# A change to a kernel

A Trainium2 kernel in raw Bass. Each change is traced through the code before it is run; then its result is given, and at the end why.

## The inputs

From the reference program:

~~~python
kernel_name = 'mk_seq_preln_d1_jaxref_r8_e7e0e7'
~~~

The reference program's inputs, by name, type and shape:

~~~text
L0_attn_x: float32 [8, 512, 128]
L0_attn_Wq: float32 [128, 1024]
L0_attn_bq: float32 [1024]
L0_attn_Wkv: float32 [128, 2048]
L0_attn_bkv: float32 [2048]
L0_attn_Wo: float32 [1024, 128]
L0_attn_bo: float32 [128]
L0_ffn_w1s: float32 [128, 512]
L0_ffn_w2s: float32 [128, 512]
L0_ffn_w3s: float32 [512, 128]
L0_ffn_W1: float32 [8, 128, 512]
L0_ffn_W2: float32 [8, 128, 512]
L0_ffn_W3: float32 [8, 512, 128]
L0_ffn_Wg: float32 [128, 8]
~~~

## The kernel

This version passes the check below. Parts that the changes do not touch are left out, as marked.

~~~python
from contextlib import ExitStack
import concourse.bass as bass
from concourse import mybir
F32 = mybir.dt.float32
F32R = mybir.dt.float32r
BF16 = mybir.dt.bfloat16
F16 = mybir.dt.float16
U32 = mybir.dt.uint32
I32 = mybir.dt.int32
ALU = mybir.AluOpType
ACT = mybir.ActivationFunctionType
AX_X = mybir.AxisListType.X
P = 128
BATCH, SEQ, EMB = 8, 512, 128
HEADS, DHEAD = 16, 64
HALF = DHEAD // 2
GROUP = P // HALF
GROUPS = HEADS // GROUP
QT = SEQ // P
UNITS = [[(0, 0), (1, 0), (1, 1)], [(2, k) for k in range(3)], [(3, k) for k in range(4)]]
NU = len(UNITS)
STEPS = GROUP * NU
BSTEPS = GROUPS * STEPS
GW = GROUP * DHEAD
TILES = BATCH * QT
EPS = 1e-5
EXPERTS, INTER = 8, 512
TOKENS = BATCH * SEQ
ROW = EMB + 1
NOBODY = TOKENS
RTILES = TILES + EXPERTS - 1
SLOTS = RTILES * P
CHUNK = INTER // P
RING = 8
AHEAD = 2
NEG = -1e30
# ... lines 37 to 49 stand in the diff
CHUNKS_PER_BATCH = sum(len(chunks_of(i)) for i in range(GROUPS))
assert CHUNKS_PER_BATCH % 2 == 0
def chunk_at(b, hg, kind, last=False):
    n = chunks_before(hg, kind, last)
    return FIRST_CHUNKS + CHUNKS_PER_BATCH * b + n, (FIRST_CHUNKS + n) % 2
def first_chunk(m):
    return m, m % 2
def end_chunk(i):
    m, bank = chunk_at(BATCH - 1, GROUPS - 1, WO, True)
    return m + 1 + i, (bank + 1 + i) % 2
def attention(nc, ctx, x, wqk, wv, wo, bqk, bv, bo, tables, x_res, xn2, logits, xt2_all, zeros_to, consts):
    def sb(name, shape, dt):
        return ctx.enter_context(nc.sbuf_tensor(name, shape, dt))
# ... lines 63 to 69 stand in the diff
    wv_lo = sb("wv_lo", [P, NG, GW], F16)
    wo_hi = sb("wo_hi", [P, 2 * NG, EMB], F16)
    wo_lo = sb("wo_lo", [P, 2 * NG, EMB], F16)
    wo_raw = xn2[:, :, :].rearrange("p t r -> p (t r)")[:, 0:2 * NG * EMB].rearrange("p (g m) -> p g m", m=EMB)
    rope = sb("rope", [P, 2, 2, 2, SEQ], F32)
    bqk_s = sb("bqk_s", [P, NG, 4], F32)
    bv_s = sb("bv_s", [P, 2 * NG], F32)
    bo_s = sb("bo_s", [P, 1], F32)
    ident = consts["ident"]
    ident_b = sb("ident_b", [P, P], BF16)
    causal = sb("causal", [P, P], BF16)
    zero_row = sb("zero_row", [P, ROW], F32)
    bias_col = sb("bias_col", [P, 1], F32)
    acc = sb("acc", [P, SEQ], F32)
    stats = sb("stats", [P, QT, 6], F32)
    mv = sb("mv", [P, QT, 2], F32)
    veps = sb("veps", [P, QT], F32)
    mhalf = sb("mhalf", [P, QT], F32)
    wait_pad = sb("wait_pad", [P, 1], F32)
    rstd = sb("rstd", [P, QT], F32)
    xn = sb("xn", [P, QT, EMB], F32)
    stats2 = sb("stats2", [P, QT, 6], F32)
    mv2 = sb("mv2", [P, QT, 2], F32)
    veps2 = sb("veps2", [P, QT], F32)
    rstd2 = sb("rstd2", [P, QT], F32)
    xn2_t = sb("xn2_t", [P, QT, EMB], F32)
    xt2 = sb("xt2", [P, SEQ], F32)
    wg_s = sb("wg_s", [P, EXPERTS], F32)
    xt_hi = sb("xt_hi", [P, 2, SEQ], F16)
    xt_lo = sb("xt_lo", [P, 2, SEQ], F16)
    k_half = sb("k_half", [P, 2, SEQ], F32)
# ... lines 101 to 109 stand in the diff
    up = sb("up", [P, 2], I32)
    down = sb("down", [P, 2], I32)
    rope_down = sb("rope_down", [P, 1], F32)
    o_up = sb("o_up", [P, 1], F32)
    o_down = sb("o_down", [P, 1], F32)
    w_up, wo_up = (up[:, i:i + 1].bitcast(F32) for i in range(2))
    w_down, wo_down = (down[:, i:i + 1].bitcast(F32) for i in range(2))
    w_pieces = ((wqk_hi, wqk_lo, 0, 1), (wv_hi, wv_lo, 0, 1), (wqk_hi, wqk_lo, 1, 2), (wqk_hi, wqk_lo, 2, NG), (wv_hi, wv_lo, 1, NG))
    def w_piece(k):
        hi, lo, g0, g1 = w_pieces[k]
        first, wide = (0, 4 * P) if hi is wqk_hi else (NG * 4 * P, GW)
        flat = (lambda t: t[:, g0:g1, :, :].rearrange("p g k m -> p (g k m)")) if hi is wqk_hi else (
            lambda t: t[:, g0:g1, :].rearrange("p g m -> p (g m)"))
        return flat(hi), flat(lo), w_raw[:, first + g0 * wide:first + g1 * wide]
    probs = [sb(f"probs{u}", [P, len(UNITS[u]) * P], F32) for u in range(NU)]
    pt_hi = [sb(f"pt_hi{u}", [P, len(UNITS[u]), P], F16) for u in range(NU)]
    pt_lo = [sb(f"pt_lo{u}", [P, len(UNITS[u]), P], F16) for u in range(NU)]
    negmax = sb("negmax", [P, 2, QT, GROUP], F32)
    rowsum = sb("rowsum", [P, 2, QT, GROUP], F32)
    recip = sb("recip", [P, QT, GROUP], F32)
    o_sb = sb("o_sb", [P, QT, GW], F32)
    ot_hi = sb("ot_hi", [P, 2, QT, P], F16)
    ot_lo = sb("ot_lo", [P, 2, QT, P], F16)
    with ExitStack() as pctx:
        ps_s = pctx.enter_context(nc.psum_tensor("ps_s", [P, 2, 512], F32))
        ps_pt = pctx.enter_context(nc.psum_tensor("ps_pt", [P, 2, 512], F32))
        ps_o = pctx.enter_context(nc.psum_tensor("ps_o", [P, 2, 2, GW], F32))
        ps_m = pctx.enter_context(nc.psum_tensor("ps_m", [P, 2, 512], F32))
        in_qkv = sem("in_qkv")
        in_rope = sem("in_rope")
        in_w = sem("in_w")
        in_next = sem("in_next")
        in_x0 = sem("in_x0")
        in_x = sem("in_x")
# ... lines 144 to 146 left out
        wsplit = sem("wsplit")
# ... lines 148 to 151 left out
        chunk = sem("chunk")
# ... lines 153 to 162 left out
        qmul = sem("qmul")
        qad = sem("qad")
        qam = sem("qam")
        radd = sem("radd")
        rhi = sem("rhi")
        rlo = sem("rlo")
        stacked = [sem(f"stacked{h}") for h in range(GROUP)]
        wsum = sem("wsum")
# ... lines 171 to 190 left out
        otd = sem("otd")
# ... lines 192 to 194 left out
        added = sem("added")
        resd = sem("resd")
        block = pctx.enter_context(nc.Block())
        def tiles_of(u):
            blocks = UNITS[u]
            return [(i, slice(P * min(n for n, b in enumerate(blocks) if b[0] == i),
                              P * (1 + max(n for n, b in enumerate(blocks) if b[0] == i))))
                    for i in sorted({b[0] for b in blocks})]
        def place(j):
            return j % NU, (j % STEPS) // NU, (j // STEPS) % 2
        @block.sync
        def _(sp):
            xr = x.rearrange("b (t p) e -> p (b t) e", p=P)
            sp.dma_start(x_res[:, QT:2 * QT, :], xr[:, 0:QT, :]).then_inc(in_x0, 16)
            sp.dma_start(w_raw[:, 0:4 * NG * P], wqk).then_inc(in_qkv, 16)
            sp.dma_start(w_raw[:, 4 * NG * P:4 * NG * P + NG * GW], wv).then_inc(in_qkv, 16)
            sp.dma_start(ident[:, :], tables["ident"]).then_inc(in_qkv, 16)
            sp.dma_start(bqk_s[:, :, :], bqk).then_inc(in_qkv, 16)
            sp.dma_start(rope[:, :, :, :, :], tables["rope"]).then_inc(in_rope, 16)
            for dst, src in ((wo_raw.rearrange("p g m -> p (g m)"), wo), (bv_s[:, :], bv),
                             (bo_s[:, :], bo.rearrange("(e o) -> e o", o=1)), (ident_b[:, :], tables["ident_b"]),
                             (causal[:, :], tables["causal"]), (wg_s[:, :], tables["wg"])):
                sp.dma_start(dst, src).then_inc(in_w, 16)
            next_consts = [name for name in consts if name != "ident"]
            for name in next_consts:
                sp.dma_start(consts[name][:, :], tables[name]).then_inc(in_next, 16)
            sp.dma_start(x_res[:, 2 * QT:, :], xr[:, QT:, :]).then_inc(in_x, 16)
            def stack_head(G, h):
                used = STEPS * (G - 1) + NU * (h + 1)
                if not isinstance(G, int):
                    used = sp.snap(used)
                if h == 0:
                    sp.wait_ge(rlo, 2 * G + 2)
# ... lines 228 to 234 stand in the diff
                    back = bass.AP(tensor=src.tensor, offset=src.offset + 3 * SEQ,
                                   ap=[list(src.ap[0]), [-SEQ, 3], [1, SEQ]])
                    sp.dma_start(low, back).then_inc(stacked[h], 16)
            def save_xn2(b):
                dst = xn2[:, bass.ds(b * QT, QT), 0:EMB] if isinstance(b, int) else xn2_slot(b)
                x_off = b * (P * SEQ) if isinstance(b, int) else sp.snap(b * (P * SEQ))
                sp.wait_ge(ln2, 13 * b + 13)
                sp.dma_start(dst, xn2_t[:, :, :]).then_inc(xn2_saved, 16)
                x_dst = bass.AP(tensor=xt2_all.tensor, offset=x_off, ap=[[SEQ, P], [1, SEQ]])
                sp.wait_ge(xt2d, b + 1)
                sp.dma_start(x_dst, xt2[:, :]).then_inc(xt2_saved, 16)
            def xn2_slot(b):
                full = xn2[:, 0:QT, 0:EMB]
                return bass.AP(tensor=full.tensor, offset=sp.snap(b * (QT * ROW)), ap=[list(a) for a in full.ap])
            def batch(b, last):
                for hg in range(NG - 1 if last else NG):
                    for h in range(GROUP):
                        stack_head(NG * b + hg + 1, h)
                    if hg == 1:
                        save_xn2(b)
            sp.sem_inc(xn2_saved, 16)
            sp.sem_inc(xt2_saved, 16)
            for h in range(GROUP):
                stack_head(0, h)
            sp.wait_ge(const, 7)
            sp.dma_start(zeros_to, zero_row[:, :].rearrange("p (o r) -> p o r", o=1).broadcast_to([P, SLOTS // P, ROW])).then_inc(filled, 16)
            for b in range(BATCH):
                batch(b, b == BATCH - 1)
            save_xn2(BATCH)
            for sm, v in ((xn2_saved, 16 * (BATCH + 2)), (xt2_saved, 16 * (BATCH + 2)), (filled, 16),
                          (in_next, 16 * len(next_consts))):
                sp.wait_ge(sm, v)
        @block.gpsimd
        def _(pool):
# ... lines 269 to 287 left out
                pool.wait_ge(ln2, 13 * b + 9)
                nc.gpsimd.tensor_tensor(rstd2[:, :], veps2[:, :], mhalf[:, :], ALU.pow).then_inc(ln2_rstd, 1)
            def normalised(out, slot, mv, rstd, ln, ln_rstd, n):
                pool.wait_ge(ln_rstd, n + 1)
                xs = x_res[:, bass.ds(slot * QT, QT), :]
                by_row = lambda a: a.unsqueeze(2).broadcast_to([P, QT, EMB])
                nc.gpsimd.tensor_tensor(out[:, :, :], xs, by_row(mv[:, :, 0]), ALU.subtract).then_inc(ln, 2)
                pool.wait_ge(ln, 13 * n + 11)
                nc.gpsimd.tensor_tensor(out[:, :, :], out[:, :, :], by_row(rstd[:, :]), ALU.mult).then_inc(ln, 2)
            def norm_rows(n):
                rstd_of(n)
                pool.wait_ge(xt_h, n)
                normalised(xn, n + 1, mv, rstd, ln, ln_rstd, n)
            def norm2_rows(b):
                rstd2_of(b)
                pool.wait_ge(xn2_saved, 16 * b + 16)
                pool.wait_ge(xt2_saved, 16 * b + 16)
                normalised(xn2_t, b, mv2, rstd2, ln2, ln2_rstd, b)
            def k_products(G):
                for ab in range(2):
                    pool.wait_ge(kbd, 2 * G + ab + 1)
                    nc.gpsimd.tensor_tensor(prod[:, 0, ab, :, :], k_half[:, ab:ab + 1, :].broadcast_to([P, 2, SEQ]),
                                            rope[:, 0, ab, :, :], ALU.mult).then_inc(kmul, 1)
            def q_first(G):
                pool.wait_ge(qad, G - 1)
                pool.wait_ge(radd, 2 * G)
                nc.gpsimd.tensor_tensor(prod[:, 1, 0, :, :], qa_half[:, :].unsqueeze(1).broadcast_to([P, 2, SEQ]),
                                        rope[:, 1, 0, :, :], ALU.mult).then_inc(qam, 1)
            def rotate(G, kq):
                if kq:
                    pool.wait_ge(qam, G)
                pool.wait_ge(qmul if kq else kmul, G + 3 if kq else 2 * G + 2)
                pool.wait_ge(rlo, 2 * (G - 1) + kq + 1)
                nc.gpsimd.tensor_tensor(rot[:, kq, :, :], prod[:, kq, 0, :, :], prod[:, kq, 1, :, :],
# ... lines 322 to 345 stand in the diff
                    norm2_rows(norm2)
# ... lines 347 to 354 stand in the diff
                        group_work(NG * b + hg + 1, b + 1 if hg == 0 and not last else None,
                                   b if hg == 1 else None, not (last and hg == NG - 2))
            rstd_of(0)
            pool.wait_ge(roped, 2)
# ... lines 359 to 364 stand in the diff
        @block.scalar
        def _(act):
# ... lines 367 to 373 stand in the diff
            def xt_high(b, at):
                m, bank = at
                act.wait_ge(chunk, m + 1)
                nc.scalar.copy(xt_hi[:, b % 2, :], ps_m[:, bank, :]).then_inc(xt_h, 1)
            def xt2_copy(b, at):
                m, bank = at
                act.wait_ge(chunk, m + 1)
                act.wait_ge(xt2_saved, 16 * b + 16)
# ... lines 382 to 388 stand in the diff
                if not first:
                    act.wait_ge(kmul, 2 * (G - 1) + ab + 1)
                nc.scalar.activation(k_half[:, ab, :], ps_m[:, bank, :], ACT.Identity, bias=bqk_s[:, hg, ab:ab + 1]).then_inc(kbd, 1)
            def q_bias(G, hg, at):
                m, bank = at
                act.wait_ge(chunk, m + 1)
                act.wait_ge(qam, G - 1)
                nc.scalar.activation(qa_half[:, :], ps_m[:, bank, :], ACT.Identity, bias=bqk_s[:, hg, QA:QA + 1]).then_inc(qad, 1)
            def v_first(G, c, par, at, first):
                m, bank = at
                act.wait_ge(chunk, m + 1)
                if not first:
                    act.wait_ge(pvd, STEPS * (G - 1) + 3)
                nc.scalar.activation(v_parts[:, par, 0, 2 * c:2 * c + 2, :].rearrange("p t d -> p (t d)"), ps_m[:, bank, :],
                                     ACT.Copy, scale=V_DOWN).then_inc(v1, 1)
            def exp(n, j):
                u, h, par = place(j)
                act.wait_ge(maxed, n + 1)
                act.wait_ge(turned, n + 1)
                for i, cols in tiles_of(u):
                    last = nc.scalar.activation(probs[u][:, cols], ps_s[:, j % 2, cols], ACT.Exp, bias=negmax[:, par, i, h:h + 1],
                                                accum_out=rowsum[:, par, i, h:h + 1])
                last.then_inc(expd, 1)
            def pt_high(n, j):
                u = j % NU
                act.wait_ge(turned, n + 4)
                act.wait_ge(pvd, n + 1)
                nc.scalar.copy(pt_hi[u][:, :, :].rearrange("p k q -> p (k q)"),
                               ps_pt[:, j % 2, 0:len(UNITS[u]) * P]).then_inc(pthi, 1)
            def ot_copy(c, at):
                m, bank = at
                act.wait_ge(chunk, m + 1)
                nc.scalar.copy(ot_hi[:, :, 2 * c:2 * c + 2, :].rearrange("p f t q -> p f (t q)"),
                               ps_m[:, bank, :].rearrange("p (f q) -> p f q", f=2)).then_inc(otd, 1)
            def batch(b, last):
                for hg in range(NG):
                    tail = last and hg == NG - 1
                    G = NG * b + hg + 1
                    for t in range(STEPS):
                        j = STEPS * hg + t
                        if not (last and j + 2 >= BSTEPS):
                            exp(BSTEPS * b + j + 2, j + 2)
                        if not (last and j + 1 >= BSTEPS):
                            pt_high(BSTEPS * b + j + 1, j + 1)
                        for c in range(2):
                            if t == SLOT_OF[(OT0, OT1)[c]]:
                                ot_copy(c, chunk_at(b, hg, OT0 + c, last))
                        if not tail:
                            for c in range(2):
# ... lines 438 to 451 stand in the diff
                w_high(k)
            act.wait_ge(in_rope, 16)
            nc.scalar.activation(rope[:, 0, :, :, :], rope[:, 0, :, :, :], ACT.Copy, scale=rope_down[:, :]).then_inc(roped, 1)
            act.wait_ge(scaled, 2)
            for ab in range(2):
                k_bias(0, ab, 0, first_chunk(1 + ab), True)
            w_high(2)
            for c in range(2):
                v_first(0, c, 0, first_chunk(5 + c), True)
            act.wait_ge(in_w, 96)
            nc.scalar.activation(probs[2][:, :].bitcast(BF16).rearrange("p (g m) -> p g m", m=EMB), wo_raw, ACT.Square,
                                 accum_out=w_sum[:, 1:2]).then_inc(wosum, 1)
            high(0, 0)
            for ab in range(2):
                k_bias(1, ab, 1, first_chunk(8 + ab), False)
            high(0, 1)
            for k in range(3, len(w_pieces)):
                w_high(k)
            act.wait_ge(woscaled, 1)
            nc.scalar.activation(wo_hi[:, :, :], wo_raw, ACT.Copy, scale=wo_up).then_inc(woh, 1)
            exp(0, 0)
            exp(1, 1)
            pt_high(0, 0)
            for b in range(BATCH):
                batch(b, b == BATCH - 1)
            for c in range(2):
                ot_copy(c, end_chunk(c))
            xt2_copy(BATCH, end_chunk(4))
        @block.vector
        def _(dve):
            dve.sem_inc(ptlo, 2)
            dve.sem_inc(normed, 1)
            dve.sem_inc(added, 1)
# ... lines 485 to 509 left out
            def xt_low(b, bank):
                dve.wait_ge(xt_h, b + 1)
                nc.vector.tensor_tensor(xt_lo[:, b % 2, :], ps_m[:, bank, :], xt_hi[:, b % 2, :], ALU.subtract).then_inc(xt_l, 1)
            def q_products(G, ab, hg, at, first):
                m, bank = at
                dve.wait_ge(chunk, m + 1)
                if not first:
                    dve.wait_ge(radd, 2 * G)
                nc.vector.scalar_tensor_tensor(
                    out=prod[:, 1, ab, :, :], in0=ps_m[:, bank, :].rearrange("p (o s) -> p o s", o=1).broadcast_to([P, 2, SEQ]),
                    scalar=bqk_s[:, hg, QA + ab:QA + ab + 1], in1=rope[:, 1, ab, :, :],
                    op0=ALU.add, op1=ALU.mult).then_inc(qmul, 1)
            def scales(k, norm, done, ready):
                dve.wait_ge(done, 1)
                n = [expo[:, k, i:i + 1] for i in range(6)]
                steps = ((n[0], norm.bitcast(I32), 23, None, ALU.arith_shift_right, None),
# ... lines 526 to 530 left out
                for i, (out, src, x, y, op, then) in enumerate(steps):
                    if i:
                        dve.wait_ge(ready, min(i, 4))
                    kinds = {} if then is None else {"op1": then}
                    nc.vector.tensor_scalar(out, src, x, y, op, **kinds).then_inc(ready, 1)
# ... lines 536 to 539 left out
            def w_low(k):
                hi, lo, raw = w_piece(k)
                dve.wait_ge(wsplit_hi, k + 1)
                nc.vector.scalar_tensor_tensor(out=lo, in0=raw, scalar=w_up, in1=hi, op0=ALU.mult, op1=ALU.subtract).then_inc(wsplit, 1)
# ... lines 544 to 569 left out
                    ALU.mult).then_inc(normed, 1)
            def ot_low(G, c, at):
                m, bank = at
                dve.wait_ge(otd, 2 * G + c + 1)
                hi = ot_hi[:, :, 2 * c:2 * c + 2, :].rearrange("p f t q -> p f (t q)")
                nc.vector.tensor_tensor(ot_lo[:, :, 2 * c:2 * c + 2, :].rearrange("p f t q -> p f (t q)"),
                                        ps_m[:, bank, :].rearrange("p (f q) -> p f q", f=2), hi, ALU.subtract).then_inc(otl, 1)
            def accumulate(hg, ordinal, at):
                m, bank = at
                dve.wait_ge(chunk, m + 1)
                if hg == 0:
                    nc.vector.tensor_scalar(acc[:, :], ps_m[:, bank, :], bias_col[:, :], None, ALU.add).then_inc(added, 1)
                else:
                    dve.wait_ge(added, ordinal + 1)
                    nc.vector.tensor_tensor(acc[:, :], ps_m[:, bank, :], acc[:, :], ALU.add).then_inc(added, 1)
            def residual(slot, at):
                m, bank = at
                dve.wait_ge(chunk, m + 1)
                xs = x_res[:, bass.ds(slot * QT, QT), :].rearrange("p t e -> p (t e)")
                nc.vector.scalar_tensor_tensor(out=xs, in0=ps_m[:, bank, :], scalar=o_down[:, :], in1=xs, op0=ALU.mult,
                                               op1=ALU.add).then_inc(resd, 1)
            def batch(b, last):
                for hg in range(NG):
                    tail = last and hg == NG - 1
                    g = NG * b + hg
                    for t in range(STEPS):
                        j = STEPS * hg + t
                        if t == STEPS - 1:
                            normalise(g, 0)
                        if not (last and j + 3 >= BSTEPS):
                            rowmax(BSTEPS * b + j + 3, j + 3)
                        if t == 0:
                            normalise(g - 1, 1)
# ... lines 603 to 609 stand in the diff
                                    v_low(g + 1, c, (hg + 1) % 2, chunk_at(b, hg, (V01, V23)[c], last)[1])
                        for c in range(2):
                            if t == SLOT_OF[OT0 + c]:
                                ot_low(g, c, chunk_at(b, hg, OT0 + c, last))
# ... lines 614 to 620 stand in the diff
                            if t == 4:
                                dve.wait_ge(resd, b + 1)
                                nc.vector.memset(wait_pad[:, :], 0.0)
                                ln_stats(b, b, stats2, mv2, ln2)
                        if hg == 2 and t == SLOT_OF[LG]:
# ... lines 626 to 633 stand in the diff
            ln_apply(1, 0, xn, mv, rstd, ln, ln_rstd)
            scales(0, ps_m[:, 1, 0:1], wnorm, scaling)
            nc.vector.tensor_scalar(rope_down[:, :], w_down, 1.0 / X_UP, None, ALU.mult).then_inc(scaled, 1)
            w_low(0)
            xt_low(0, 0)
            bqk_flat = bqk_s[:, :, :].rearrange("p g k -> p (g k)")
            nc.vector.tensor_scalar(bqk_flat, bqk_flat, w_up, X_UP, ALU.mult, ALU.mult).then_inc(scaled, 1)
            w_low(1)
            dve.wait_ge(in_rope, 16)
            dve.wait_ge(scaled, 1)
            rope_q = rope[:, 1, :, :, :].rearrange("p a h s -> p (a h s)")
            nc.vector.tensor_scalar(rope_q, rope_q, rope_down[:, :], None, ALU.mult).then_inc(roped, 1)
            dve.wait_ge(roped, 2)
            for ab in range(2):
                q_products(0, ab, 0, first_chunk(3 + ab), True)
            w_low(2)
            for c in range(2):
                v_low(0, c, 0, first_chunk(5 + c)[1])
            for kq in range(2):
                dve.wait_ge(qmul if kq else kmul, 2)
                nc.vector.tensor_tensor(rot[:, kq, :, :], prod[:, kq, 0, :, :], prod[:, kq, 1, :, :], ALU.add).then_inc(radd, 1)
# ... lines 655 to 661 stand in the diff
                w_low(k)
            scales(1, ps_s[:, 1, 0:1], wonorm, woscaling)
            nc.vector.tensor_scalar(o_up[:, :], w_up, wo_up, X_UP * V_DOWN, ALU.mult, ALU.mult).then_inc(woscaled, 1)
            nc.vector.tensor_scalar(o_down[:, :], w_down, wo_down, 1.0 / (X_UP * V_DOWN), ALU.mult, ALU.mult).then_inc(woscaled, 1)
            dve.wait_ge(woscaled, 2)
            dve.wait_ge(bsum, 1)
            nc.vector.scalar_tensor_tensor(out=bias_col[:, :], in0=ps_s[:, 0, 0:1], scalar=bo_s[:, :], in1=o_up[:, :],
                                           op0=ALU.add, op1=ALU.mult).then_inc(biased, 1)
            dve.wait_ge(woh, 1)
            nc.vector.scalar_tensor_tensor(out=wo_lo[:, :, :], in0=wo_raw, scalar=wo_up, in1=wo_hi[:, :, :],
                                           op0=ALU.mult, op1=ALU.subtract).then_inc(wol, 1)
            for n in range(3):
                rowmax(n, n)
            pt_low(0, 0)
            dve.wait_ge(in_x, 16)
            for b in range(BATCH):
                batch(b, b == BATCH - 1)
            normalise(NG * BATCH - 1, 1)
            for c in range(2):
                ot_low(NG * BATCH, c, end_chunk(c))
            accumulate(NG - 1, NG * BATCH, end_chunk(2))
            residual(BATCH, end_chunk(3))
            dve.wait_ge(resd, BATCH + 1)
            ln_stats(BATCH, BATCH, stats2, mv2, ln2)
            ln_veps(BATCH, mv2, veps2, ln2, 1.0)
            dve.wait_ge(xn2_saved, 16 * BATCH + 16)
            ln_apply(BATCH, BATCH, xn2_t, mv2, rstd2, ln2, ln2_rstd)
            take_logits(BATCH, end_chunk(5))
        @block.tensor
        def _(pe):
            pe.sem_inc(turned, 3)
            pe.sem_inc(pvd, 3)
            def split3(out, a_hi, a_lo, b_hi, b_lo, start=True, stop=True):
                nc.tensor.matmul(out, a_hi, b_hi, start=start, stop=False)
                nc.tensor.matmul(out, a_hi, b_lo, start=False, stop=False)
                return nc.tensor.matmul(out, a_lo, b_hi, start=False, stop=stop)
            def bank_read(kind, g, hg, b, last):
                order = [(i, k) for i in range(NG) for k in chunks_of(i, last)]
                at = order.index((hg, kind))
# ... lines 701 to 706 left out
                if before in (KA, KB):
                    pe.wait_ge(kbd, 2 * (g + 2) + 1 + before - KA)
                elif before == QA:
                    pe.wait_ge(qad, g + 1)
                elif before == QB:
                    pe.wait_ge(qmul, g + 4)
                elif before in (OT0, OT1):
                    pe.wait_ge(otl, 2 * g + 1 + before - OT0)
                elif before in (V01, V23):
                    pe.wait_ge(v2, 2 * (g + 1) + 1 + before - V01)
                elif before == WO:
                    pe.wait_ge(added, g + 2)
                elif before == BACK:
                    pe.wait_ge(resd, b + 1)
                elif before == LNT:
                    pe.wait_ge(xt_l, b + 2)
                elif before == LN2:
                    pe.wait_ge(xt2d, b + 1)
                elif before == LG:
                    pe.wait_ge(lgd, b + 1)
            def project_qk(kind, hg, bank, x):
                split3(ps_m[:, bank, :], wqk_hi[:, hg, kind, :], wqk_lo[:, hg, kind, :], xt_hi[:, x, :], xt_lo[:, x, :]).then_inc(chunk, 1)
            def project_v(c, hg, bank, x):
                for u in range(2):
                    t = 2 * c + u
                    last = split3(ps_m[:, bank, u * GW:(u + 1) * GW], xt_hi[:, x, t * P:(t + 1) * P], xt_lo[:, x, t * P:(t + 1) * P],
                                  wv_hi[:, hg, :], wv_lo[:, hg, :])
                last.then_inc(chunk, 1)
            def project(kind, G, bank):
                hg, x = G % NG, G // NG % 2
                if kind <= QB:
                    project_qk(kind, hg, bank, x)
                else:
                    project_v(0 if kind == V01 else 1, hg, bank, x)
# ... lines 741 to 766 left out
            def scores(n, j, g):
                u, h, _ = place(j)
                if u == 0:
                    pe.wait_ge(stacked[h], 64 * (g + 1))
# ... lines 771 to 788 left out
            def values(n, j, g):
# ... lines 790 to 795 left out
                for blk, (i, k) in enumerate(UNITS[u]):
                    out = ps_o[:, i // 2, i % 2, h * DHEAD:(h + 1) * DHEAD]
                    for pt, parts in ((pt_hi[u], (0, 1)), (pt_lo[u], (0,))):
                        for v in parts:
                            last = nc.tensor.matmul(out, pt[:, blk, :], v_parts[:, par, v, k, h * DHEAD:(h + 1) * DHEAD],
                                                    start=(k == 0 and pt is pt_hi[u] and v == 0),
                                                    stop=(k == i and pt is pt_lo[u]))
                last.then_inc(pvd, 1)
            def issue(kind, g, hg, b, bank):
                if kind in (KA, KB, QA):
                    if hg == 2:
                        pe.wait_ge(xt_l, b + 2)
                    project(kind, g + 2, bank)
                elif kind in (QB, V01, V23):
                    project(kind, g + 1, bank)
                elif kind in (OT0, OT1):
                    turn_o(kind - OT0, 2 * g + kind - OT0 + 1, bank)
                elif kind == BACK:
                    pe.wait_ge(added, g + 1)
                    turn_back(bank)
                elif kind == LNT:
                    turn_x(b + 1, xn, ln, bank)
                elif kind == LN2:
                    turn_x(b, xn2_t, ln2, bank)
                elif kind == LG:
                    router(b, bank)
            def batch(b, last):
                for hg in range(NG):
                    g = NG * b + hg
                    for t in range(STEPS):
# ... lines 826 to 831 left out
                        wo_bank = chunk_at(b, hg, WO, last)[1]
                        if t == SLOT_OF[WO]:
                            out_project((hg + NG - 1) % NG, 1, wo_bank).then_inc(chunk, 1)
                        for kind in chunks_of(hg, last):
                            if t == SLOT_OF[kind] and kind != WO:
                                bank_read(kind, g, hg, b, last)
                                issue(kind, g, hg, b, chunk_at(b, hg, kind, last)[1])
                        if t == SLOT_OF[WO] - 1:
                            bank_read(WO, g, hg, b, last)
# ... lines 841 to 846 left out
            pe.wait_ge(wsum, 1)
            nc.tensor.matmul(ps_m[:, 1, 0:1], ones_f[:, :], w_sum[:, 0:1], start=True, stop=True).then_inc(wnorm, 1)
            pe.wait_ge(wsplit, 1)
            pe.wait_ge(xt_l, 1)
            project(KA, 0, 1)
            for m, (kind, hg, read, value) in enumerate((
                    (KB, 0, xt_l, 1), (QA, 0, kbd, 1), (QB, 0, kbd, 2), (V01, 0, qmul, 1),
                    (V23, 0, qmul, 2), (QA, 1, v2, 1), (KA, 1, v2, 2), (KB, 1, qmul, 3))):
                if kind == V01:
                    pe.wait_ge(wsplit, 2)
                if kind == QA and hg == 1:
                    pe.wait_ge(wsplit, 3)
                pe.wait_ge(read, value)
                project(kind, hg, m % 2)
# ... lines 861 to 865 left out
            nc.tensor.matmul(ps_s[:, 1, 0:1], ones_f[:, :], w_sum[:, 1:2], start=True, stop=True).then_inc(wonorm, 1)
            pe.wait_ge(wsplit, len(w_pieces))
# ... lines 868 to 887 left out
def mixture(nc, ctx, x_res, xn2, logits, xt2_all, routed, base, w_shared, w_experts, consts, out):
    def sb(name, shape, dt):
        return ctx.enter_context(nc.sbuf_tensor(name, shape, dt))
# ... lines 891 to 893 left out
    WALL = 3 * INTER
# ... lines 895 to 897 left out
    w_raw = sb("w_raw", [P, 2, WALL], F32)
# ... lines 899 to 916 left out
    xt_raw = sb("xt_raw", [P, 2, SEQ], F32)
    xt_hi = sb("fxt_hi", [P, 2, SEQ], F32R)
    xt_lo = sb("fxt_lo", [P, 2, SEQ], F32R)
# ... lines 920 to 980 left out
    def _(sp):
        for v in range(2):
# ... lines 983 to 985 left out
            sp.dma_start(w_raw[:, v, :], w_experts[v]).then_inc(in_w[v], 16)
# ... lines 987 to 990 left out
        def pair(k, last):
            for v in range(2):
                b = 2 * k + v
                if not last:
                    e_off = (b + 2) * (P * WALL)
                    x_off = (b + 3) * (P * SEQ)
                    sp.wait_ge(sxl, b + 1)
                    sp.dma_start(xt_raw[:, v, :], bass.AP(tensor=xt2_all.tensor, offset=x_off, ap=[[SEQ, P], [1, SEQ]])
                                 ).then_inc(in_x[v], 16)
                    sp.wait_ge(wlo, b + 1)
                    sp.dma_start(w_raw[:, v, :], bass.AP(tensor=w_experts.tensor, offset=e_off, ap=[[WALL, P], [1, WALL]])
                                 ).then_inc(in_w[v], 16)
            for v in range(2):
                b = 2 * k + v
                dst, src = base[bass.ds(b * SEQ, SEQ), :], x_res[:, bass.ds((b + 1) * QT, QT), :]
# ... lines 1006 to 1009 left out
                sp.dma_start(dst, src).then_inc(based, 16)
# ... lines 1011 to 1027 left out
    def _(pool):
        nc.gpsimd.memset(yt[:, 1, :], 0.0).then_inc(zero, 1)
        pool.wait_ge(slotted, 2)
        for b in range(BATCH):
# ... lines 1032 to 1036 left out
            for first in range(0, WALL, PIECE):
                part = slice(first, first + PIECE)
                ins = nc.gpsimd.tensor_tensor(we_lo[:, b, part], w_raw[:, b % 2, part], we_hi[:, b, part].bitcast(F32), ALU.subtract)
# ... lines 1040 to 1068 left out
    def _(act):
        act.sem_inc(sye, 2)
        act.wait_ge(in_ws, 16)
        nc.scalar.copy(ws_hi[:, :], ws_raw[:, :]).then_inc(wshi, 1)
        def x_high(k, v):
            act.wait_ge(in_x[v], 16 * k + 16)
            nc.scalar.copy(xt_hi[:, v, :], xt_raw[:, v, :]).then_inc(sxh, 1)
# ... lines 1076 to 1079 left out
        def h_high(s, p):
            act.wait_ge(shm, s + 3)
            act.wait_ge(syc, s + 1)
            nc.scalar.copy(ht_hi[:, p, :], hid[:, p, :]).then_inc(shh, 1)
        def w_high(k, v):
            act.wait_ge(in_w[v], 16 * k + 16)
            e = 2 * k + v
            nc.scalar.copy(we_hi[:, bass.ds(e, 1), :].rearrange("p o w -> p (o w)"), w_raw[:, v, :]).then_inc(whi, 1)
        def y_copy(b, v):
            act.wait_ge(syc, CHUNK * b + CHUNK + 2)
            act.wait_ge(syt, b + 1)
            nc.scalar.copy(yt[:, v, :], ps_y[:, v, :]).then_inc(sye, 1)
# ... lines 1092 to 1111 left out
        def row_high(j, v):
            act.wait_ge(rxt, j + 1)
            nc.scalar.copy(rxt_hi[:, v % 2, :], ps_x[:, 0:P]).then_inc(rxh, 1)
# ... lines 1115 to 1118 left out
        def turned_high(j, v):
            act.wait_ge(rht, j + 1)
            nc.scalar.copy(ht_hi[:, v % 2, :], ps_t[:, :]).then_inc(rhh, 1)
# ... lines 1122 to 1138 left out
    def _(dve):
# ... lines 1140 to 1171 left out
        src, d = 0, 1
        while d < T:
            V.tensor_copy(cum[1 - src][:, :, 0:d], cum[src][:, :, 0:d])
            link(V.tensor_tensor(cum[1 - src][:, :, d:], cum[src][:, :, d:], cum[src][:, :, 0:T - d], ALU.add))
            src, d = 1 - src, 2 * d
        link(V.tensor_tensor(excl[:, :, :], counts, cum[src][:, :, :], ALU.subtract))
        link(V.tensor_scalar(count_i[:, :], cum[src][:, :, T - 1], float(P - 1), None, ALU.add))
# ... lines 1179 to 1371 left out
def build(nc, t, out):
    dram = lambda name, shape: nc.dram_tensor(name, shape, F32, kind="Internal").ap()
    routed = dram("routed", [SLOTS, ROW])
    base = dram("base", [TOKENS, EMB])
    xt2_all = dram("xt2_all", [BATCH + 1, P, SEQ])
    with ExitStack() as ctx:
        sb = lambda name, shape, dt: ctx.enter_context(nc.sbuf_tensor(name, shape, dt))
# ... lines 1379 to 1390 left out
def kernel(**inputs):
# ... lines 1392 to 1397 left out
    def halves(w):
        w = w.reshape(w.shape[0], GROUPS, GROUP, 2, HALF)
        return w.transpose(0, 1, 3, 2, 4).reshape(w.shape[0], GROUPS, 2, P)
    wq, wkv = a["L0_attn_Wq"], a["L0_attn_Wkv"]
    wqk = np.concatenate([halves(wkv[:, :H * D]), halves(wq)], axis=2).reshape(P, -1)
    bqk = np.concatenate([halves(a["L0_attn_bkv"][None, :H * D]), halves(a["L0_attn_bq"][None])], axis=2)
    inv = (np.float32(1.0) / np.float32(10000.0) ** (np.arange(0, D, 2, dtype=np.float32) / np.float32(D))).astype(np.float32)
    ang = np.arange(SEQ, dtype=np.float32)[:, None] * inv[None, :]
# ... lines 1406 to 1431 left out
    t = {k: nc.dram_tensor(k + "_dram", v.shape, _mybir.dt.from_np(v.dtype), kind="ExternalInput").ap() for k, v in arrays.items()}
    out = nc.dram_tensor("out_dram", a["L0_attn_x"].shape, F32, kind="ExternalOutput").ap()
# ... lines 1434 to 1436 left out
~~~

## The check

Each version is built for the chip and then run in the instruction-level simulator with its race detector on. The run must end, and the outputs must be finite and agree with the reference within bounds. A version can fail by a data race, a semaphore race, a deadlock, NaN or inf, wrong values, a read of memory that it has not written, or a refusal by the build. The simulator fills memory that was never written with NaN and refuses most reads of bytes that still belong to an earlier tile. The race detector takes semaphore waits and drains, with what follows from them, as order. Queue order serves between TensorE's matmuls and transposes, except in the row-tile case below; on another engine it does not order a compute instruction's write after an earlier compute instruction's read, whatever the distance. It also counts as data races, when nothing orders them, two engines on one PSUM bank and 32-partition quadrant, reads included; two matmuls from different row tiles of one tiling mode into one bank and quadrant; and two Pool instructions in which different Q7 cores both read or both write the same 16 partitions, the cores being counted from each operand's start partition. A wait on an engine's compute instruction covers its earlier compute instructions. Most reads of SBUF or PSUM bytes last written under another tensor's name are refused, padding included.

## Change 1, to the kernel above

~~~diff
--- before.py
+++ after.py
@@ -37,13 +37,13 @@
 X_UP = 2.0 ** 12
 V_DOWN = 2.0 ** -16
 KA, KB, QA, QB, OT0, OT1, V01, V23, WO, BACK, LNT, LN2, LG = range(13)
-SLOT_OF = {QB: 0, OT0: 1, OT1: 2, LNT: 3, BACK: 3, QA: 4, KA: 5, KB: 6, WO: 8, V01: 9, V23: 10, LN2: 11, LG: 11}
+SLOT_OF = {QB: 0, OT0: 1, OT1: 2, BACK: 3, LNT: 7, QA: 4, KA: 5, KB: 6, WO: 8, V01: 9, V23: 10, LN2: 11, LG: 11}
 FIRST_CHUNKS = 10
 def chunks_of(hg, last=False):
     kinds = [OT0, OT1, WO]
     kinds += [] if last and hg == GROUPS - 1 else [QB, V01, V23]
     kinds += [] if last and hg >= GROUPS - 2 else [KA, KB, QA]
-    kinds += {1: [BACK, LN2], 2: [LG] if last else [LG, LNT]}.get(hg, [])
+    kinds += {1: [BACK, LN2] if last else [BACK, LN2, LNT], 2: [LG]}.get(hg, [])
     return sorted(kinds, key=lambda k: (SLOT_OF[k], -k))
 def chunks_before(hg, kind, last=False):
     return sum(len(chunks_of(i, last)) for i in range(hg)) + chunks_of(hg, last).index(kind)
@@ -63,7 +63,6 @@
     def sem(name):
         return ctx.enter_context(nc.semaphore(name))
     NG = GROUPS
-    w_raw = sb("aw_raw", [P, NG * (4 * P + GW)], F32)
     wqk_hi = sb("wqk_hi", [P, NG, 4, P], F16)
     wqk_lo = sb("wqk_lo", [P, NG, 4, P], F16)
     wv_hi = sb("wv_hi", [P, NG, GW], F16)
@@ -101,9 +100,10 @@
     qa_half = sb("qa_half", [P, SEQ], F32)
     prod = sb("prod", [P, 2, 2, 2, SEQ], F32)
     rot = sb("rot", [P, 2, 2, SEQ], F32)
-    halves = sb("halves", [P, 2, 4, SEQ], F32R)
+    halves = [sb(f"halves{i}", [P, 2, 4, SEQ], F32R) for i in range(2)]
     stack = [sb(f"stack{h}", [P, 3, SEQ], F32R) for h in range(GROUP)]
     v_parts = sb("v_parts", [P, 2, 2, QT, GW], F16)
+    w_raw = halves[1][:, :, :, :].rearrange("p a k s -> p (a k s)").bitcast(F32)[:, 0:NG * (4 * P + GW)]
     w_sum = sb("w_sum", [P, 2], F32)
     ones_f = sb("ones_f", [P, P], F32)
     expo = sb("expo", [P, 2, 6], I32)
@@ -228,7 +228,7 @@
                 if not isinstance(G, int) or G > 0:
                     sp.wait_ge(scored, used)
                 for ab in range(2):
-                    src = halves[HALF * h:HALF * (h + 1), ab, :, :].bitcast(F32)
+                    src = halves[G % 2][HALF * h:HALF * (h + 1), ab, :, :].bitcast(F32)
                     dst = stack[h][HALF * ab:HALF * (ab + 1), :, :].bitcast(F32)
                     sp.dma_start(dst, src[:, 0:3, :]).then_inc(stacked[h], 16)
                     low = stack[h][2 * HALF + HALF * ab:2 * HALF + HALF * (ab + 1), :, :].bitcast(F32)
@@ -322,24 +322,26 @@
                                         ALU.add).then_inc(radd, 1)
             def high(G, kq):
                 pool.wait_ge(radd, 2 * G + kq + 1)
-                if kq == 0:
+                if G == 1:
+                    pool.wait_ge(wsplit, len(w_pieces))
+                if G > 1:
                     for h in range(GROUP):
-                        pool.wait_ge(stacked[h], 64 * G)
-                nc.gpsimd.tensor_copy(halves[:, :, kq, :], rot[:, kq, :, :]).then_inc(rhi, 1)
+                        pool.wait_ge(stacked[h], 64 * (G - 1))
+                nc.gpsimd.tensor_copy(halves[G % 2][:, :, kq, :], rot[:, kq, :, :]).then_inc(rhi, 1)
             def k_low(G):
                 pool.wait_ge(rhi, 2 * G + 1)
-                nc.gpsimd.tensor_tensor(halves[:, :, 3, :], rot[:, 0, :, :], halves[:, :, 0, :].bitcast(F32),
+                nc.gpsimd.tensor_tensor(halves[G % 2][:, :, 3, :], rot[:, 0, :, :], halves[G % 2][:, :, 0, :].bitcast(F32),
                                         ALU.subtract).then_inc(rlo, 1)
             def q_low(G):
                 pool.wait_ge(rhi, 2 * G + 2)
-                nc.gpsimd.tensor_tensor(halves[:, :, 2, :], rot[:, 1, :, :], halves[:, :, 1, :].bitcast(F32),
+                nc.gpsimd.tensor_tensor(halves[G % 2][:, :, 2, :], rot[:, 1, :, :], halves[G % 2][:, :, 1, :].bitcast(F32),
                                         ALU.subtract).then_inc(rlo, 1)
             def group_work(G, norm=None, norm2=None, next_k=True):
-                high(G, 0)
-                k_low(G)
                 rotate(G, 1)
                 high(G, 1)
                 q_low(G)
+                if norm is not None:
+                    norm_rows(norm)
                 if next_k:
                     q_first(G + 1)
                 if norm2 is not None:
@@ -347,8 +349,8 @@
                 if next_k:
                     k_products(G + 1)
                     rotate(G + 1, 0)
-                if norm is not None:
-                    norm_rows(norm)
+                    high(G + 1, 0)
+                    k_low(G + 1)
             def batch(b, last):
                 for hg in range(NG):
                     if not (last and hg == NG - 1):
@@ -359,6 +361,8 @@
             k_products(0)
             k_products(1)
             rotate(1, 0)
+            high(1, 0)
+            k_low(1)
             for b in range(BATCH):
                 batch(b, b == BATCH - 1)
             rstd2_of(BATCH)
@@ -367,7 +371,7 @@
             act.sem_inc(expd, 3)
             act.wait_ge(in_qkv, 64)
             squares = rot[:, :, :, :].rearrange("p k h s -> p (k h s)").bitcast(BF16)
-            nc.scalar.activation(squares[:, 0:NG * (4 * P + GW)], w_raw[:, :], ACT.Square, accum_out=w_sum[:, 0:1]).then_inc(wsum, 1)
+            nc.scalar.activation(squares[:, 0:NG * (4 * P + GW)], w_raw, ACT.Square, accum_out=w_sum[:, 0:1]).then_inc(wsum, 1)
             def w_high(k):
                 hi, _, raw = w_piece(k)
                 nc.scalar.activation(hi, raw, ACT.Copy, scale=w_up).then_inc(wsplit_hi, 1)
@@ -382,7 +386,7 @@
                 nc.scalar.copy(xt2[:, :], ps_m[:, bank, :]).then_inc(xt2d, 1)
             def high(G, kq):
                 act.wait_ge(radd, 2 * G + kq + 1)
-                nc.scalar.copy(halves[:, :, kq, :], rot[:, kq, :, :]).then_inc(rhi, 1)
+                nc.scalar.copy(halves[G % 2][:, :, kq, :], rot[:, kq, :, :]).then_inc(rhi, 1)
             def k_bias(G, ab, hg, at, first):
                 m, bank = at
                 act.wait_ge(chunk, m + 1)
@@ -438,14 +442,14 @@
                                 if t == SLOT_OF[(V01, V23)[c]]:
                                     v_first(G, c, (hg + 1) % 2, chunk_at(b, hg, (V01, V23)[c], last), False)
                         if t == SLOT_OF[QA] and not (last and hg >= NG - 2):
-                            q_bias(G + 1, (hg + 2) % NG, chunk_at(b, hg, QA))
+                            q_bias(G + 1, (hg + 2) % NG, chunk_at(b, hg, QA, last))
                         for kind in (KA, KB):
                             if t == SLOT_OF[kind] and not (last and hg >= NG - 2):
-                                k_bias(G + 1, kind, (hg + 2) % NG, chunk_at(b, hg, kind), False)
+                                k_bias(G + 1, kind, (hg + 2) % NG, chunk_at(b, hg, kind, last), False)
                         if hg == 1 and t == SLOT_OF[LN2]:
-                            xt2_copy(b, chunk_at(b, hg, LN2))
-                        if hg == 2 and not last and t == SLOT_OF[LNT]:
-                            xt_high(b + 1, chunk_at(b, hg, LNT))
+                            xt2_copy(b, chunk_at(b, hg, LN2, last))
+                        if hg == 1 and not last and t == SLOT_OF[LNT]:
+                            xt_high(b + 1, chunk_at(b, hg, LNT, last))
             xt_high(0, first_chunk(0))
             act.wait_ge(scaled, 1)
             for k in range(2):
@@ -603,7 +607,7 @@
                         if not (last and j + 1 >= BSTEPS):
                             pt_low(BSTEPS * b + j + 1, j + 1)
                         if t == SLOT_OF[QB] and not tail:
-                            q_products(g + 1, 1, (hg + 1) % NG, chunk_at(b, hg, QB), False)
+                            q_products(g + 1, 1, (hg + 1) % NG, chunk_at(b, hg, QB, last), False)
                         if not tail:
                             for c in range(2):
                                 if t == SLOT_OF[(V01, V23)[c]]:
@@ -614,7 +618,7 @@
                         if t == SLOT_OF[WO]:
                             accumulate((hg + NG - 1) % NG, g, chunk_at(b, hg, WO, last))
                         if hg == 1 and t == SLOT_OF[BACK]:
-                            residual(b, chunk_at(b, hg, BACK))
+                            residual(b, chunk_at(b, hg, BACK, last))
                         if t == STEPS - 2:
                             reciprocals(g, hg % 2)
                         if hg == 1:
@@ -626,8 +630,8 @@
                             take_logits(b, chunk_at(b, hg, LG, last))
                         if hg == 0 and t == 3 and not last:
                             ln_stats(b + 2, b + 1, stats, mv, ln)
-                        if hg == 2 and not last and t == SLOT_OF[LNT]:
-                            xt_low(b + 1, chunk_at(b, hg, LNT)[1])
+                        if hg == 1 and not last and t == SLOT_OF[LNT]:
+                            xt_low(b + 1, chunk_at(b, hg, LNT, last)[1])
             dve.wait_ge(in_x0, 16)
             ln_stats(1, 0, stats, mv, ln)
             ln_veps(0, mv, veps, ln, X_UP ** -2)
@@ -655,7 +659,7 @@
             q_products(1, 0, 1, first_chunk(7), False)
             for kq in range(2):
                 dve.wait_ge(rhi, kq + 1)
-                nc.vector.tensor_tensor(halves[:, :, 2 if kq else 3, :], rot[:, kq, :, :], halves[:, :, kq, :].bitcast(F32),
+                nc.vector.tensor_tensor(halves[0][:, :, 2 if kq else 3, :], rot[:, kq, :, :], halves[0][:, :, kq, :].bitcast(F32),
                                         ALU.subtract).then_inc(rlo, 1)
             dve.wait_ge(in_w, 96)
             for k in range(3, len(w_pieces)):
~~~

### Trace

1. Hunks in order.
 - `SLOT_OF`/`chunks_of`: LNT moves from hg 2 slot 3 to hg 1 slot 7, absent in the last batch.
 - The tensor `aw_raw` goes; `halves` becomes two tensors; `w_raw` becomes an F32 view of `halves[1]`.
 - `stack_head` reads `halves[G % 2]`.
 - Pool: `high` gets new waits; `k_low`/`q_low` are indexed by parity; `high(G+1,0)` and `k_low(G+1)` run at the end of `group_work(G)`; `norm_rows` moves up; `high(1,0)`, `k_low(1)` join the prologue.
 - ACT: `squares` and `high` operands; `chunk_at` gets `last`; `xt_high` goes to hg 1.
 - DVE: `chunk_at` gets `last`; `xt_low` goes to hg 1; prologue lows use `halves[0]`.

2. Chunk numbers. STEPS is 12, so slot 7 exists. A non-last hg 1 runs QB, OT0, OT1, BACK, QA, KA, KB, LNT, WO, V01, V23, LN2: 12 chunks. hg 2 has 10, hg 0 and hg 3 have 9. The sum is 40, as before (11+11+9+9), and even. In the last batch hg 1 has 11, so every index after KB shifts there. Could a consumer still count with `last=False`? `q_products`, `residual`, `q_bias`, `k_bias` and `xt2_copy` now pass `last`; V, OT, WO and LG already did; `end_chunk` uses True. PE issues with `last` as well, so numbers and banks agree.

3. Bank reuse in `ps_m`. In hg 1, LNT follows KA by two and waits `kbd`; WO follows KB. V01 follows LNT and waits `xt_l >= b + 2`, which `xt_low(b+1)` raises. LN2 follows V01. At t=7 LNT is issued in the kind loop, before `if t == SLOT_OF[WO] - 1: bank_read(WO...)`, so its `chunk` increment precedes WO's at t=8. In the last batch V01 follows KB and waits `kbd`. The lookup lines of `bank_read` are left out; its printed waits fit this order. ACT reads the LNT bank, DVE reads it after `xt_h`, and PE rewrites it after `xt_l`, so no two engines overlap on that bank.

4. `xt_hi[(b+1) % 2]` is written at hg 1 of batch b. Are projections still reading it? `project` uses `x = G // NG % 2`; at hg 1 the groups are g+1=4b+2 and g+2=4b+3, slot b%2. The other slot last served group 4b-1, issued in batch b-1. ACT waits on the LNT chunk, behind all those matmuls. First projection to read the new data: QA at hg 2, group 4b+4, after `pe.wait_ge(xt_l, b + 2)`. Ordered.

5. `norm_rows(b+1)` at hg 0. It waits `xt_h >= b+1`, met by `xt_high(b)` in batch b-1 (or the prologue for b=0), so `xn` is no longer being read. Its statistics come from DVE at hg 0, t=3. Could this hold up something DVE needs before t=3? `q_low(G)` already precedes it, so `stack(G)` is not delayed. `q_bias(G+1)` needs `q_first(G)`, one group back, and `k_bias(G+1)` needs `k_products(G)`, also one back. LNT at hg 1 t=7 then finds `xn` ready. No cycle appears.

6. `w_raw` inside `halves1`. Size: NG*(512+256)=3072 words of 4096. The view is F32 over a 4-byte type, and DMA, ACT and DVE may address it. It is written by the two DMAs under `in_qkv`, under the same tensor name, and only those columns are read. Readers are `squares`, `w_high(0..4)` and `w_low(0..4)`. The first overwriter is Pool's `high(1,0)`, which has `pool.wait_ge(wsplit, len(w_pieces))`, that is 5. Increment 5 is `w_low(4)`, which waited `wsplit_hi >= 5`, behind every ACT read. This closes the alias on all readers.

7. Semaphore sharing in the prologue. `k_low(1)` now raises `rlo` with no wait on `stacked`, so could it fill the count of `stack_head(0)`, which wants 2? The two DVE increments of `rlo` precede `w_low(3)` and `w_low(4)` on DVE, and `wsplit >= 5` covers them. Likewise `rhi` 1 and 2 come from ACT; DVE waited for both before those `w_low`s. So Pool's `rhi` 3 and `rlo` 3 come strictly later. Neither is a semaphore race.

8. Middle trip, G=6. Pool order: `high(6,0)`, `k_low(6)` at the end of `group_work(5)`, then `rotate(6,1)`, `high(6,1)`, `q_low(6)`, and later `rotate(7,0)`, `high(7,0)`, `k_low(7)`. Counts: `radd` 13, 14, 15; `rhi` 13, 14, 15; `rlo` 13, 14, 15. The waits 2G+1 and 2G+2 match. `rotate(7,0)` waits `rlo >= 13`, after the reads of `rot[0]` by `high(6,0)` and `k_low(6)`. `rotate(6,1)` waits `rlo >= 12`, `q_low(5)`. `k_products(7)` rewrites `prod[:,0]` after `rotate(6,0)`: `high(6,0)` waited `radd >= 13`, which orders write after read.

9. Reuse of `halves[0]` at G=6. Outside Pool, the former readers are the DMAs of stack(4). `high(6,0)` waits `stacked[h] >= 64*5=320`. Four DMAs of 16 per group give 64, and stack(4) ends at 320. Could stack(5) increments fill that count early? `stack_head(5,h)` first waits `scored` for group 4's head h, whose `scores` waited `stacked[h] >= 64*5`. Hence stack(4) landed before. The Trainium skill warns that two DMAs in flight on one semaphore can mix; here the generations are separated by that wait. Within a generation only the full count is used.

10. First and last reuse. `high(2,0)` waits 64, stack(0) on `halves[0]`. `high(1,·)` needs no stack. The last group is 31: `group_work(30)` does `high(31,0)`; `group_work(31)` has `next_k` False and stops. Stack(31) waits `rlo >= 64`, which is `q_low(31)`.

11. Deadlock through moved waits. At the end of `group_work(G)`, `high(G+1,0)` needs stack(G-1), which needs `q_low(G-1)` and scores of group G-2. In the prologue it needs `w_low(4)`; ACT and DVE reach that without later Pool work, as `rotate(1,0)` needs only `rlo >= 1` and `kmul`. `save_xn2(b)` still follows LN2 at slot 11, fed by `norm2_rows` in `group_work(4b+2)` before its `high`. Progress holds.

12. Space. Removed 12288 bytes, added 16384: +4096 per partition. Printed attention tensors come to about 165 KB; `x_res`, `xn2` and `logits` would add about 38 KB if sized by batch, against about 208 KiB, but the `consts` sizes are left out, so the total cannot be formed. It remains a risk and shows no fault.

13. Weighing. No fault followed from the printed lines. The riskiest new access is Pool's `high(1,0)` writing over the raw weights; `pool.wait_ge(wsplit, len(w_pieces))` closes it, and `stacked[h] >= 64 * (G - 1)` closes the two-buffer reuse. The residual doubt is SBUF space and the hidden lines of `bank_read`. The forecast is that it should pass.

Verdict before the run: it passes the check (chance of passing: 83 in 100).

### Result

The version passed the check. It also gave the right result on a Trainium2 chip.

## Why change 1 passed

A near version failed with a data race:

~~~text
PsumBankConflict: PSUM bank conflict (core 0): DVE READ(ps_m) and the earlier Activation READ(ps_m) both use PSUM bank 7, partitions 0-31, and nothing orders them: the earlier instruction is Activation instruction #1093 and engine DVE is only synchronized with Activation instructions through #1089.
Prior Instruction I-4816 : ACT TensorCopy wait:S[chunk]>=312 out=[dt.float16@ot_hi_set:[[1024, 128], [512, 2], [1, 256]]] in=[dt.float32@ps_m_set+512:[[1024, 128], [1, 512]]]  update:S[otd]++1
[cut]
~~~

From that version to this one (the hunks that bear on the fault; 2 others are left out):

~~~diff
--- before.py
+++ after.py
@@ -443,12 +443,12 @@
                                     v_first(G, c, (hg + 1) % 2, chunk_at(b, hg, (V01, V23)[c], last), False)
                         if t == SLOT_OF[QA] and not (last and hg >= NG - 2):
-                            q_bias(G + 1, (hg + 2) % NG, chunk_at(b, hg, QA))
+                            q_bias(G + 1, (hg + 2) % NG, chunk_at(b, hg, QA, last))
                         for kind in (KA, KB):
                             if t == SLOT_OF[kind] and not (last and hg >= NG - 2):
-                                k_bias(G + 1, kind, (hg + 2) % NG, chunk_at(b, hg, kind), False)
+                                k_bias(G + 1, kind, (hg + 2) % NG, chunk_at(b, hg, kind, last), False)
                         if hg == 1 and t == SLOT_OF[LN2]:
-                            xt2_copy(b, chunk_at(b, hg, LN2))
+                            xt2_copy(b, chunk_at(b, hg, LN2, last))
                         if hg == 1 and not last and t == SLOT_OF[LNT]:
-                            xt_high(b + 1, chunk_at(b, hg, LNT))
+                            xt_high(b + 1, chunk_at(b, hg, LNT, last))
             xt_high(0, first_chunk(0))
             act.wait_ge(scaled, 1)
@@ -608,5 +608,5 @@
                             pt_low(BSTEPS * b + j + 1, j + 1)
                         if t == SLOT_OF[QB] and not tail:
-                            q_products(g + 1, 1, (hg + 1) % NG, chunk_at(b, hg, QB), False)
+                            q_products(g + 1, 1, (hg + 1) % NG, chunk_at(b, hg, QB, last), False)
                         if not tail:
                             for c in range(2):
~~~

The easiest break is the chunk numbering once LNT moves into hg 1. `chunks_of` gives hg 1 twelve chunks, but eleven in the last batch, so in the last batch a call without `last` overcounts hg 2's QB by one and flips its bank.

In the last batch the base is 10 + 40·7 = 290. hg 0 takes 290–298 and hg 1 takes 299–309, so at hg 2 QB is 310 in bank 0 and OT0 is 311 in bank 1. The near version's `chunk_at(b, hg, QB)` yields 311, bank 1. `q_products` then waits `chunk >= 312` and reads the bank that `ot_copy` reads.

The message's Activation copy to `ot_hi` has that wait and that operand, `ps_m_set+512`. The DVE instruction is cut off; `q_products` is the likely one. The rule, from the check and the message, is that two engines on one bank and quadrant conflict when nothing orders them, reads included. The Trainium skill's PSUM page agrees for trn2.

`chunk_at(b, hg, QB, last)` restores 310 and bank 0. The near version's `xt2_copy` was wrong too: LN2 as 310 in bank 0 instead of 309 in bank 1, which by the code means wrong data (no run shows it separately). Before this change hg 1 had eleven chunks in every batch, so omitting `last` was harmless for these calls.

The trace in hindsight. The forecast was right. Step 2 decided it: it found the last batch's hg 1 one chunk shorter and matched the consumers' `last` arguments with PE's. It did not work out the hg 2 QB number or the flipped bank.

Step 12 is false in "about 165 KB": the printed attention tensors add up to about 162,000 bytes, `halves` counted twice. Its total rested on left-out sizes; the passing build settles space.

Step 3 rested on the hidden lookup in `bank_read`; the run settles that for the simulator, and the correct chip result agrees. Step 13 named the `halves[1]` alias as riskiest; `pool.wait_ge(wsplit, len(w_pieces))` does close it, but the near version broke at the numbering.

To carry over. When a chunk is moved to an earlier group and is missing in the last trip, recount chunk numbers and bank parity for the last trip, and check that every consumer passes the same `last` flag as the producer.
